# A change to a kernel

A Trainium2 kernel in raw Bass. Each change is traced through the code before it is run; then its result is given, and at the end why.

## The inputs

From the reference program:

~~~python
kernel_name = 'mk_adaln_ffn_d1_seqx_r4_f74301'
_drawn_inputs = setup_inputs
def setup_inputs(seed: int=0):
    np.random.seed(seed)
    _w = jnp.asarray
    def _rec_inputs():
        import jax
        import jax.numpy as jnp
        _rk = jax.random.key(seed)
        x = -1.394e-06 + 0.9999 * jax.random.normal(jax.random.fold_in(_rk, 1), (16, 256, 512), jnp.float32)
        _lenS = 256 - jax.random.randint(jax.random.fold_in(_rk, 7), (16,), 0, max(1, 256 // 4) + 1, jnp.int32)
        _lenS2 = 256 - jax.random.randint(jax.random.fold_in(_rk, 8), (16,), 0, max(1, 256 // 4) + 1, jnp.int32)
        cond_2048 = -0.00499425 + 1.0058 * jax.random.normal(jax.random.fold_in(_rk, 11), (16, 512), jnp.float32)
        return (x, cond_2048)
    x, cond_2048 = _rec_inputs()
    def _L0_cond_setup():
        import jax, jax.numpy as jnp
        import numpy as np
        B, T, D = (16, 128, 512)
        key = jax.random.key(seed)
        k0, k1, k2, k3 = jax.random.split(key, 4)
        scale = 1.0 / np.sqrt(D)
        return {'initial_state': jax.random.normal(k0, (B, D), jnp.float32), 'inputs': jax.random.normal(k1, (B, T, D), jnp.float32), 'W_ih': jax.random.normal(k2, (D, 3 * D), jnp.float32) * scale, 'W_hh': jax.random.normal(k3, (D, 3 * D), jnp.float32) * scale, 'b_ih': jnp.zeros((3 * D,), jnp.float32), 'b_hh': jnp.zeros((3 * D,), jnp.float32)}
    _L0_cond_all = _L0_cond_setup()
    _L0_cond_in = {k: v for k, v in _L0_cond_all.items() if k in ('W_ih', 'W_hh', 'b_ih', 'b_hh')}
    del _L0_cond_all
    def _L0_ffn_setup():
        import jax, jax.numpy as jnp
        import numpy as np
        IN_F, OUT_F = (512, 512)
        N_EXPERTS, RANK, TOP_K = (8, 128, 2)
        key = jax.random.key(seed)
        k_x, k_r, k_a, k_b = jax.random.split(key, 4)
        hidden_states = jax.random.normal(k_x, (4, 1024, IN_F), dtype=jnp.float32)
        router_w = jax.random.normal(k_r, (IN_F, N_EXPERTS), dtype=jnp.float32) * IN_F ** (-0.5)
        Wa = jax.random.normal(k_a, (N_EXPERTS, IN_F, RANK), dtype=jnp.float32) * IN_F ** (-0.5)
        Wb = jax.random.normal(k_b, (N_EXPERTS, RANK, OUT_F), dtype=jnp.float32) * RANK ** (-0.5)
        return {'hidden_states': hidden_states, 'router_w': router_w, 'Wa': Wa, 'Wb': Wb}
    _L0_ffn_all = _L0_ffn_setup()
    _L0_ffn_in = {k: v for k, v in _L0_ffn_all.items() if k in ('router_w', 'Wa', 'Wb')}
    del _L0_ffn_all
    return {'x': x, 'cond_2048': cond_2048, 'L0_cond_W_ih': _L0_cond_in['W_ih'], 'L0_cond_W_hh': _L0_cond_in['W_hh'], 'L0_cond_b_ih': _L0_cond_in['b_ih'], 'L0_cond_b_hh': _L0_cond_in['b_hh'], 'L0_ffn_router_w': _L0_ffn_in['router_w'], 'L0_ffn_Wa': _L0_ffn_in['Wa'], 'L0_ffn_Wb': _L0_ffn_in['Wb']}
def setup_inputs(seed=0):
    import zlib
    import numpy as np
    out = dict(_drawn_inputs(seed))
    spreads = {'L0_cond_b_ih': (0.0, 0.1), 'L0_cond_b_hh': (0.0, 0.1)}
    factors = {}
    for name, (base, spread) in spreads.items():
        noise = np.random.default_rng([zlib.crc32(name.encode()), seed]).standard_normal(out[name].shape)
        drawn = base * np.exp(spread * noise) if base else spread * noise
        out[name] = jnp.asarray(drawn.astype(out[name].dtype))
    for name, factor in factors.items():
        out[name] = (out[name] * factor).astype(out[name].dtype)
    return out
~~~

## The kernel

This version passes the check below. Lines that stand in the diff are not repeated here, as marked.

~~~python
from contextlib import ExitStack
import concourse.bass as bass
from concourse import mybir
F32 = mybir.dt.float32
F16 = mybir.dt.float16
BF16 = mybir.dt.bfloat16
U32 = mybir.dt.uint32
ALU = mybir.AluOpType
ACT = mybir.ActivationFunctionType
P = 128
PART_SCALE = 128.0
PROD_SCALE = PART_SCALE * PART_SCALE
TERMS = ((0, 0), (0, 1), (1, 0))
NORM_FLOOR = 1e-12
def wait(eng, sem, value):
    if isinstance(value, int) and value <= 0:
        return
    eng.wait_ge(sem, value)
def gru_moe_kernel(nc, x, cond, W_ih, W_hh, b_ih, b_hh, router_w, Wa, Wb, out):
    B, T, D = x.shape
    NE, _, R = Wa.shape
    K = D // P
    S = P // B
    NB = T // S
# ... lines 25 to 30 stand in the diff
            return ctx.enter_context(nc.sbuf_tensor(name, shape, dt))
        def ps(name, shape):
            return ctx.enter_context(nc.psum_tensor(name, shape, F32))
        def sem(name):
            return ctx.enter_context(nc.semaphore(name))
        whh32 = sb("whh32", [P, K, 3, K, P])
        wih32 = sb("wih32", [P, K, 3, K, P])
        wa32 = wih32[:, :, :, :, :].rearrange("p k g j c -> p (k g j c)")[:, 0:K * NE * R].rearrange(
            "p (k e r) -> p k e r", k=K, e=NE)
        wb32 = whh32[:, :, :, :, :].rearrange("p k g j c -> p (k g j c)")[:, 0:NE * D].rearrange(
            "p (e n) -> p e n", e=NE)
        rw32 = sb("rw32", [P, K, NE])
        whh = sb("whh", [P, 2, K, K, G], F16)
        wih = sb("wih", [P, 2, K, K, G], F16)
# ... lines 45 to 62 stand in the diff
        omz = sb("omz", [P, P])
        rhn = sb("rhn", [P, P])
# ... lines 65 to 70 stand in the diff
        sq2 = sb("sq2", [P, 2 * P])
        sqs = sb("sqs", [P, P])
        logit = sb("logit", [P, NE])
        ssum = sb("ssum", [P, 1])
        norm = sb("norm", [P, 1])
        normf = sb("normf", [P, 1])
        rnorm = sb("rnorm", [P, 1])
        top = sb("top", [P, 8])
        top_at = sb("top_at", [P, 8], U32)
        top_no = sb("top_no", [P, 8])
        gap = sb("gap", [P, 2])
        wt = sb("wt", [P, 2])
        wts = sb("wts", [P, 2])
        pick = sb("pick", [P, 2, NE])
        comb = sb("comb", [P, NE])
        y = sb("y", [P, 2, 2, P], F16)
        xres = sb("xres", [P, D])
# ... lines 88 to 109 stand in the diff
        xpart_done = sem("xpart_done")
        gates_done = sem("gates_done")
        rz_ready = sem("rz_ready")
        omz_ready = sem("omz_ready")
        rhn_ready = sem("rhn_ready")
        npre_ready = sem("npre_ready")
        n_ready = sem("n_ready")
        z_turned = sem("z_turned")
        v_ready = sem("v_ready")
        u_ready = sem("u_ready")
        u_turned = sem("u_turned")
        hhi_ready = sem("hhi_ready")
        h_ready = sem("h_ready")
        hlo_ready = sem("hlo_ready")
        hfhi_ready = sem("hfhi_ready")
        hflo_ready = sem("hflo_ready")
        sq_step = sem("sq_step")
        logits_done = sem("logits_done")
        ssum_done = sem("ssum_done")
        router_read = sem("router_read")
        top_step = sem("top_step")
        norm_ready = sem("norm_ready")
        rnorm_step = sem("rnorm_step")
        wt_ready = sem("wt_ready")
        comb_step = sem("comb_step")
        y_done = sem("y_done")
        yhi_ready = sem("yhi_ready")
        ylo_ready = sem("ylo_ready")
        o_done = sem("o_done")
# ... lines 139 to 171 stand in the diff
            def store(f):
# ... lines 173 to 195 stand in the diff
                store(i - 1)
            load_x(0, NB)
            load_residual(NB - 2)
            store(NB - 2)
            load_residual(NB - 1)
            store(NB - 1)
# ... lines 202 to 217 stand in the diff
                wait(pool, h_ready, (f + 1) * S + 1)
                h = hist[:, :, :, :].rearrange("p k s b -> p (k s b)")
                nc.gpsimd.tensor_tensor(sq[:, :], h, h, ALU.mult).then_inc(sq_step, 1)
                wait(pool, sq_step, f * SQ_STEPS + 1)
                nc.gpsimd.tensor_tensor(sq2[:, :], sq[:, 0:2 * P], sq[:, 2 * P:4 * P], ALU.add).then_inc(sq_step, 1)
                wait(pool, sq_step, f * SQ_STEPS + 2)
                wait(pool, ssum_done, f)
                nc.gpsimd.tensor_tensor(sqs[:, :], sq2[:, 0:P], sq2[:, P:2 * P], ALU.add).then_inc(sq_step, 1)
            def root(f):
                wait(pool, router_read, 2 * (f + 1))
                nc.gpsimd.tensor_tensor(norm[:, :], ssum[:, :], half_pow[:, :], ALU.pow).then_inc(norm_ready, 1)
            with pool.Fori(1, NB + 1) as i:
                square(i - 1)
# ... lines 231 to 242 stand in the diff
                wait(act, gates_done, n + 1)
                nc.scalar.activation(rz[:, :], g[:, P:3 * P], ACT.Sigmoid, scale=1 / PROD_SCALE).then_inc(rz_ready, 1)
                wait(act, rz_ready, n + 1)
                nc.scalar.activation(omz[:, :], rz[:, P:2 * P], ACT.Copy, scale=-PART_SCALE,
                                     bias=PART_SCALE).then_inc(omz_ready, 1)
                wait(act, npre_ready, n + 1)
                nc.scalar.activation(nn[:, :], npre[:, :], ACT.Tanh, scale=1 / PROD_SCALE).then_inc(n_ready, 1)
            def split_states(f):
                wait(act, h_ready, (f + 1) * S + 1)
                wait(act, y_done, f * NE)
                nc.scalar.activation(hf[:, 0, :, :], hist[:, :, :, :].rearrange("p k s b -> p k (s b)"),
                                     ACT.Copy).then_inc(hfhi_ready, 1)
            def split_y(m, e):
                wait(act, y_done, m + 1)
                wait(act, o_done, m - 1 if e else m)
                nc.scalar.activation(y[:, e % 2, 0, :], ybank[e % 2][:, 0:P], ACT.Copy,
                                     scale=1 / PART_SCALE).then_inc(yhi_ready, 1)
            def weigh(f):
                wait(act, rnorm_step, (f + 1) * RN_STEPS)
                wait(act, top_step, (f + 1) * TOP_STEPS)
                nc.scalar.activation(wt[:, :], gap[:, :], ACT.Sigmoid, scale=rnorm[:, :]).then_inc(wt_ready, 1)
            def block_of(i, gru=True, ffn=True):
                for s in range(S):
                    if s == 0 and ffn:
                        split_states(i - 1)
                    if gru:
                        gru_step(i * S + s, s)
                        if s == 5:
                            split_x(i + 1)
                    if not ffn:
                        split_weights(N_GRU_SPLITS + s)
                        if s == 7:
                            split_weights(N_GRU_SPLITS + 8)
                    if ffn:
                        if s <= 6:
                            split_y((i - 1) * NE + s, s)
                        if s == 1:
                            weigh(i - 1)
# ... lines 281 to 288 stand in the diff
                split_weights(n)
            block_of(0, ffn=False)
            with act.Fori(1, NB) as i:
                block_of(i)
# ... lines 293 to 302 stand in the diff
                q, q1 = s % 2, (s + 1) % 2
                wait(dve, rz_ready, n + 1)
# ... lines 305 to 319 stand in the diff
                    wait(dve, hfhi_ready, i)
                    wait(dve, hflo_ready, i)
                    wait(dve, sq_step, (i - 1) * SQ_STEPS + 1)
                nc.vector.tensor_tensor(hist[:, :, s, :], uTq, v[:, :, :], ALU.add).then_inc(h_ready, 1)
                wait(dve, h_ready, n + 2)
                wait(dve, hhi_ready, n + 2)
                nc.vector.tensor_tensor(st[:, q1, 1, :, B * q1:B * q1 + B], hist[:, :, s, :],
                                        st[:, q1, 0, :, B * q1:B * q1 + B], ALU.subtract).then_inc(hlo_ready, 1)
            def split_states(f):
                wait(dve, hfhi_ready, f + 1)
                nc.vector.tensor_tensor(hf[:, 1, :, :], hist[:, :, :, :].rearrange("p k s b -> p k (s b)"),
                                        hf[:, 0, :, :], ALU.subtract).then_inc(hflo_ready, 1)
            def split_y(m, e):
                wait(dve, yhi_ready, m + 1)
                nc.vector.scalar_tensor_tensor(out=y[:, e % 2, 1, :], in0=ybank[e % 2][:, 0:P],
                                               scalar=1 / PART_SCALE, in1=y[:, e % 2, 0, :],
                                               op0=ALU.mult, op1=ALU.subtract).then_inc(ylo_ready, 1)
            def rank_experts(f):
                wait(dve, logits_done, f + 1)
                wait(dve, ssum_done, f + 1)
                nc.vector.tensor_copy(logit[:, :], rbank[:, 0:NE]).then_inc(router_read, 1)
                wait(dve, router_read, 2 * f + 1)
                nc.vector.tensor_copy(ssum[:, :], rbank[:, NE:NE + 1]).then_inc(router_read, 1)
                nc.vector.max(top[:, :], logit[:, :]).then_inc(top_step, 1)
                t0 = f * TOP_STEPS
                wait(dve, top_step, t0 + 1)
                nc.vector.tensor_tensor(gap[:, 0:1], top[:, 0:1], top[:, 1:2], ALU.subtract).then_inc(top_step, 1)
                nc.vector.tensor_tensor(gap[:, 1:2], top[:, 1:2], top[:, 0:1], ALU.subtract).then_inc(top_step, 1)
                nc.vector.max_index(top_at[:, :], top[:, :], logit[:, :]).then_inc(top_step, 1)
                wait(dve, top_step, t0 + 4)
                nc.vector.tensor_copy(top_no[:, :], top_at[:, :]).then_inc(top_step, 1)
            def invert_norm(f):
                r0 = f * RN_STEPS
                wait(dve, norm_ready, f + 1)
                nc.vector.tensor_scalar(normf[:, :], norm[:, :], NORM_FLOOR * PART_SCALE, PART_SCALE,
                                        ALU.max, ALU.mult).then_inc(rnorm_step, 1)
                wait(dve, rnorm_step, r0 + 1)
                nc.vector.reciprocal(rnorm[:, :], normf[:, :]).then_inc(rnorm_step, 1)
            def combine(f):
                c0 = f * COMB_STEPS
                wait(dve, wt_ready, f + 1)
                nc.vector.tensor_scalar(wts[:, :], wt[:, :], 1 / PROD_SCALE, None, ALU.mult).then_inc(comb_step, 1)
                wait(dve, top_step, (f + 1) * TOP_STEPS)
                wait(dve, comb_step, c0 + 1)
                for t in range(2):
                    nc.vector.tensor_scalar(pick[:, t, :], expert_no[:, :], top_no[:, t:t + 1], wts[:, t:t + 1],
                                            ALU.is_equal, ALU.mult).then_inc(comb_step, 1)
                wait(dve, comb_step, c0 + 3)
# ... lines 368 to 374 stand in the diff
                    wait(dve, xres_loaded, 16 * (f + 1))
                if e == NE - 1:
                    wait(dve, out_sent, 16 * f)
                wait(dve, acc_done, m)
                nc.vector.scalar_tensor_tensor(out=(outb if e == NE - 1 else acc)[:, :], in0=bank[:, :],
                                               scalar=comb[:, e:e + 1], in1=(xres if e == 0 else acc)[:, :],
                                               op0=ALU.mult, op1=ALU.add).then_inc(acc_done, 1)
            def block_of(i, gru=True, ffn=True):
                f = i - 1
                for s in range(S):
                    if s == 0 and ffn:
# ... lines 386 to 391 stand in the diff
                        split_weights(N_GRU_SPLITS + s)
                        if s == 7:
                            split_weights(N_GRU_SPLITS + 8)
                    if ffn:
                        if s <= 6:
                            split_y(f * NE + s, s)
                        if s == 6:
                            split_y(f * NE + 7, 7)
                        if s == 0:
                            rank_experts(f)
                        if s == 1:
                            invert_norm(f)
                            combine(f)
                        if s >= 1:
# ... lines 406 to 431 stand in the diff
            split_x(0)
            for n in range(N_GRU_SPLITS):
                split_weights(n)
            block_of(0, ffn=False)
            with dve.Fori(1, NB) as i:
                block_of(i)
# ... lines 438 to 463 stand in the diff
                    mm.then_inc(xpart_done, 1)
            def state_part(n, s):
                g = gates[s // 2 % 2]
                for ph, pw in TERMS:
                    if pw == 0:
                        wait(pe, (hhi_ready, hlo_ready)[ph], n + 1)
                    for k in range(K):
                        for j in range(K):
                            mm = nc.tensor.matmul(g[32 * j:32 * j + 32, P:4 * P], st[:, s % 2, ph, k, :],
                                                  whh[:, pw, k, j, :], start=False, stop=True,
                                                  skip_group_check=True)
                mm.then_inc(gates_done, 1)
# ... lines 476 to 482 stand in the diff
                        mm = nc.tensor.matmul(rbank[:, 0:NE], hf[:, ph, k, :], rw[:, pw, k, :], start=(n == 0),
                                              stop=(n == 3 * K - 1), skip_group_check=True)
                        n += 1
                mm.then_inc(logits_done, 1)
            def sum_squares(f):
                wait(pe, sq_step, (f + 1) * SQ_STEPS)
                nc.tensor.matmul(rbank[:, NE:NE + 1], sqs[:, :], ones[:, :], start=False, stop=True,
                                 skip_group_check=True).then_inc(ssum_done, 1)
            def expert_down(f, e):
                m = f * NE + e
                wait(pe, ylo_ready, m - 1 if e else m)
                n = 0
                for k in range(K):
                    for ph, pw in TERMS:
                        mm = nc.tensor.matmul(ybank[e % 2][:, 0:P], wa[:, pw, k, e, :], hf[:, ph, k, :],
                                              start=(n == 0), stop=(n == 3 * K - 1))
                        n += 1
# ... lines 500 to 508 stand in the diff
                mm.then_inc(o_done, 1)
            def block_of(i, gru=True, ffn=True):
                f = i - 1
                for s in range(S):
                    n = i * S + s
                    if gru:
                        state_part(n, s)
                    if ffn:
                        if s == 0:
                            logits(f)
                        if s <= 6:
                            expert_down(f, s)
                        if s == 6:
                            expert_down(f, 7)
# ... lines 523 to 536 stand in the diff
                        if 1 <= s <= 6:
                            expert_up(f, s - 1)
# ... lines 539 to 554 stand in the diff
                block_of(i)
            block_of(NB, gru=False)
_INS = ['x', 'cond_2048', 'L0_cond_W_ih', 'L0_cond_W_hh', 'L0_cond_b_ih', 'L0_cond_b_hh', 'L0_ffn_router_w',
        'L0_ffn_Wa', 'L0_ffn_Wb']
def kernel(**inputs):
    import numpy as np
    import concourse.bacc as bacc
    from concourse.bass_utils import run_bass_kernel_spmd
    nc = bacc.Bacc("TRN2", target_bir_lowering=False, num_devices=1)
    arrays, args = {}, []
    for name in _INS:
        a = np.ascontiguousarray(inputs[name])
        arrays[f"in_{name}"] = a
        args.append(nc.dram_tensor(f"in_{name}", a.shape, mybir.dt.from_np(a.dtype), kind="ExternalInput").ap())
    shape = inputs['x'].shape
    args.append(nc.dram_tensor("out_0", shape, F32, kind="ExternalOutput").ap())
    gru_moe_kernel(nc, *args)
    return run_bass_kernel_spmd(nc, [arrays], core_ids=[0]).results[0]["out_0"]
~~~

## The check

Each version is built for the chip and then run in the instruction-level simulator with its race detector on. The run must end, and the outputs must be finite and agree with the reference within bounds. A version can fail by a data race, a semaphore race, a deadlock, NaN or inf, wrong values, a read of memory that it has not written, or a refusal by the build. The simulator fills memory that was never written with NaN and refuses most reads of bytes that still belong to an earlier tile.

## Change 1, to the kernel above

~~~diff
--- before.py
+++ after.py
@@ -25,6 +25,7 @@
     G = 3 * P
     assert B * 2 == 32 and R == P and D == K * P and K == 4 and NE == S == 8
     x_blocks = x.rearrange("b (n t) d -> n t b d", t=S)
+    x_parts = x.rearrange("b (n r q) (j c) -> n j q b r c", q=2, r=S // 2, j=K)
     out_blocks = out.rearrange("b (n t) d -> n t b d", t=S)
     with ExitStack() as ctx:
         def sb(name, shape, dt=F32):
@@ -45,18 +46,19 @@
         wa = sb("wa", [P, 2, K, NE, R], F16)
         wb = sb("wb", [P, 2, NE, D], F16)
         rw = sb("rw", [P, 2, K, NE], F16)
-        bias32 = sb("bias32", [2, K, 4, P])
-        bias_rest = sb("bias_rest", [2, K * 4 * P])
-        bias_part = sb("bias_part", [2, K * 4 * P], BF16)
-        bias_rows = sb("bias_rows", [P, K, 4 * P], BF16)
-        bias_ones = sb("bias_ones", [P, 32], BF16)
-        ident = sb("ident", [P, P])
+        bias32 = sb("bias32", [2 * K * 4, P])
+        bias_rest = sb("bias_rest", [2 * K * 4, 2, P])
+        bias_part = sb("bias_part", [2 * K * 4, 3, P], BF16)
+        bias_rows = sb("bias_rows", [P, 4 * P], BF16)
+        bias_sel = sb("bias_sel", [P, K, 32], BF16)
         ones = sb("ones", [P, 1])
         half_pow = sb("half_pow", [P, 1])
         expert_no = sb("expert_no", [P, NE])
-        cond_sb = sb("cond_sb", [B, D])
-        xin = sb("xin", [P, D])
-        xp = sb("xp", [P, 2, K, P], F16)
+        cond_sb = sb("cond_sb", [P, P])
+        cond_t = sb("cond_t", [P, K, 32])
+        xin = sb("xin", [P, S // 2, P])
+        xt = sb("xt", [P, S // 2, K, 32])
+        xp = sb("xp", [P, 2, S // 2, K, 32], F16)
         st = sb("st", [P, 2, 2, K, 32], F16)
         hist = sb("hist", [P, K, S, B])
         rz = sb("rz", [P, 2 * P])
@@ -65,6 +67,8 @@
         npre = sb("npre", [P, P])
         nn = sb("nn", [P, P])
         u = sb("u", [P, P])
+        zt = sb("zt", [P, K, 32])
+        ut = sb("ut", [P, K, 32])
         v = sb("v", [P, K, B])
         hf = sb("hf", [P, 2, K, P], F16)
         sq = sb("sq", [P, K * P])
@@ -88,22 +92,21 @@
         acc = sb("acc", [P, D])
         outb = sb("outb", [P, D])
         gates = [ps(f"gates{i}", [P, 4 * P]) for i in range(2)]
-        turned = ps("turned", [P, 4 * P])
-        xturn = ps("xturn", [P, 4 * P])
         ybank = [ps(f"ybank{i}", [P, 4 * P]) for i in range(2)]
-        obank = ps("obank", [P, 4 * P])
+        obank = [ps(f"obank{i}", [P, 4 * P]) for i in range(2)]
         rbank = ps("rbank", [P, 4 * P])
-        zT = turned[:, 0:P].rearrange("p (k c) -> p k c", c=32)
-        uT = turned[:, P:2 * P].rearrange("p (k c) -> p k c", c=32)
-        c0T = turned[:, 0:K * B].rearrange("p (k c) -> p k c", c=B)
         consts_ready = sem("consts_ready")
-        small_loaded = sem("small_loaded")
-        whh_loaded, wih_loaded, wa_loaded, wb_loaded = (sem(f"w{n}_loaded") for n in ("hh", "ih", "a", "b"))
+        cond_loaded = sem("cond_loaded")
+        bias_loaded = sem("bias_loaded")
+        bias_placed = sem("bias_placed")
+        whh_loaded = [sem(f"whh{k}_loaded") for k in range(K)]
+        wih_loaded = [sem(f"wih{k}_loaded") for k in range(K)]
+        wa_loaded, wb_loaded, rw_loaded = sem("wa_loaded"), sem("wb_loaded"), sem("rw_loaded")
         hi_split = sem("hi_split")
         weights_split = sem("weights_split")
         bias_step = sem("bias_step")
         xin_loaded = sem("xin_loaded")
-        c0_turned = sem("c0_turned")
+        cond_turned = sem("cond_turned")
         x_turned = sem("x_turned")
         xhi_ready = sem("xhi_ready")
         xlo_ready = sem("xlo_ready")
@@ -139,33 +142,35 @@
         acc_done = sem("acc_done")
         xres_loaded = sem("xres_loaded")
         out_sent = sem("out_sent")
-        N_CONST = 7
+        N_CONST = 8
         SQ_STEPS, TOP_STEPS, RN_STEPS, COMB_STEPS = 3, 5, 2, 4
+        N_XIN = 16 * 2 * K
         SPLITS = []
         for k in range(K):
             for g in range(3):
-                SPLITS.append((whh_loaded, whh32[:, k, g, :, :],
-                               [whh[:, p, k, :, g * P:(g + 1) * P] for p in range(2)]))
-        N_HH_SPLITS = len(SPLITS)
+                r0 = (g + 1) % 3 * P
+                SPLITS.append((wih_loaded[k], 16, wih32[:, k, g, :, :],
+                               [wih[:, p, k, :, r0:r0 + P] for p in range(2)]))
+        N_IH_SPLITS = len(SPLITS)
         for k in range(K):
             for g in range(3):
-                r0 = (g + 1) % 3 * P
-                SPLITS.append((wih_loaded, wih32[:, k, g, :, :],
-                               [wih[:, p, k, :, r0:r0 + P] for p in range(2)]))
+                SPLITS.append((whh_loaded[k], 16, whh32[:, k, g, :, :],
+                               [whh[:, p, k, :, g * P:(g + 1) * P] for p in range(2)]))
         N_GRU_SPLITS = len(SPLITS)
-        SPLITS.append((small_loaded, rw32[:, :, :], [rw[:, p, :, :] for p in range(2)]))
+        SPLITS.append((rw_loaded, 16 * K, rw32[:, :, :], [rw[:, p, :, :] for p in range(2)]))
+        for k in range(K):
+            SPLITS.append((wa_loaded, 16 * K * K, wa32[:, k, :, :], [wa[:, p, k, :, :] for p in range(2)]))
         for e in range(0, NE, 2):
-            SPLITS.append((wb_loaded, wb32[:, e:e + 2, :], [wb[:, p, e:e + 2, :] for p in range(2)]))
-        for k in range(K):
-            SPLITS.append((wa_loaded, wa32[:, k, :, :], [wa[:, p, k, :, :] for p in range(2)]))
-        LOADED = {whh_loaded: 16, wih_loaded: 16, small_loaded: 16 * 8, wb_loaded: 16, wa_loaded: 16 * K}
-        N_SMALL = 16 * 8
+            SPLITS.append((wb_loaded, 16, wb32[:, e:e + 2, :], [wb[:, p, e:e + 2, :] for p in range(2)]))
         block = ctx.enter_context(nc.Block())
         @block.sync
         def _(sp):
             def load_x(blk, n):
                 wait(sp, x_turned, n)
-                sp.dma_start(xin[:, :], x_blocks[blk]).then_inc(xin_loaded, 16)
+                for j in range(K):
+                    for q in range(2):
+                        p0 = 32 * j + B * q
+                        sp.dma_start(xin[p0:p0 + B, :, :], x_parts[blk, j, q]).then_inc(xin_loaded, 16)
             def load_residual(f):
                 wait(sp, acc_done, f * NE)
                 sp.dma_start(xres[:, :], x_blocks[f]).then_inc(xres_loaded, 16)
@@ -173,23 +178,35 @@
                 wait(sp, acc_done, (f + 1) * NE)
                 sp.dma_start(out_blocks[f], outb[:, :]).then_inc(out_sent, 16)
             load_x(0, 0)
-            sp.dma_start(cond_sb[:, :], cond).then_inc(small_loaded, 16)
-            sp.dma_start(whh32[:, :, :, :, :].rearrange("p k g j c -> p k (g j c)"),
-                         W_hh.rearrange("(k p) n -> p k n", p=P)).then_inc(whh_loaded, 16)
-            wait(sp, consts_ready, N_CONST)
             for row, b, gs in ((0, b_ih, ((0, 1), (1, 2), (2, 0))), (1, b_hh, ((0, 1), (1, 2), (2, 3)))):
                 for g, region in gs:
-                    sp.dma_start(bias32[row:row + 1, :, region, :],
-                                 b[g * D:(g + 1) * D].rearrange("(a j c) -> a j c", a=1, c=P)
-                                 ).then_inc(small_loaded, 16)
-            sp.dma_start(rw32[:, :, :], router_w.rearrange("(k p) e -> p k e", p=P)).then_inc(small_loaded, 16)
+                    wait(sp, consts_ready, 1)
+                    r0 = row * 4 * K + region
+                    sp.dma_start(bias32[r0:r0 + 4 * (K - 1) + 1:4, :],
+                                 b[g * D:(g + 1) * D].rearrange("(j c) -> j c", c=P)).then_inc(bias_loaded, 16)
+            wait(sp, consts_ready, 2)
+            for j in range(K):
+                sp.dma_start(cond_sb[32 * j:32 * j + B, :], cond[:, j * P:(j + 1) * P]).then_inc(cond_loaded, 16)
+            wait(sp, bias_step, 5)
+            wait(sp, consts_ready, 3)
+            for n in range(3):
+                for row in range(2):
+                    r0, s0 = 2 * n + row, row * 4 * K
+                    for j in range(K):
+                        sp.dma_start(bias_rows[6 * j + r0:6 * j + r0 + 1, :], bias_part[s0 + 4 * j:s0 + 4 * j + 4, n, :]).then_inc(bias_placed, 16)
+            for k in range(K):
+                for j in range(K):
+                    d0 = j * P + k * 32
+                    sp.dma_start(rw32[32 * j:32 * j + 32, k, :], router_w[d0:d0 + 32, :]).then_inc(rw_loaded, 16)
             load_x(1, 1)
-            wait(sp, weights_split, N_HH_SPLITS)
+            wait(sp, weights_split, N_IH_SPLITS)
+            for k in range(K):
+                for j in range(K):
+                    d0 = j * P + k * 32
+                    sp.dma_start(wa32[32 * j:32 * j + 32, k, :, :],
+                                 Wa[:, d0:d0 + 32, :].rearrange("e p r -> p e r")).then_inc(wa_loaded, 16)
+            wait(sp, weights_split, N_GRU_SPLITS)
             sp.dma_start(wb32, Wb.rearrange("e r n -> r e n")).then_inc(wb_loaded, 16)
-            wait(sp, weights_split, N_GRU_SPLITS)
-            for k in range(K):
-                sp.dma_start(wa32[:, k, :, :], Wa[:, k * P:(k + 1) * P, :].rearrange("e p r -> p e r")
-                             ).then_inc(wa_loaded, 16)
             with sp.Fori(1, NB - 1) as i:
                 load_x(i + 1, i + 1)
                 load_residual(i - 1)
@@ -202,16 +219,21 @@
             wait(sp, out_sent, 16 * NB)
         @block.gpsimd
         def _(pool):
-            nc.gpsimd.memset(bias32[:, :, :, :], 0.0).then_inc(consts_ready, 1)
-            nc.gpsimd.memset(bias_rows[:, :, :], 0.0).then_inc(consts_ready, 1)
-            nc.gpsimd.memset(bias_ones[:, :], PROD_SCALE).then_inc(consts_ready, 1)
+            nc.gpsimd.memset(bias32[:, :], 0.0).then_inc(consts_ready, 1)
+            nc.gpsimd.memset(cond_sb[:, :], 0.0).then_inc(consts_ready, 1)
+            nc.gpsimd.memset(bias_rows[:, :], 0.0).then_inc(consts_ready, 1)
+            nc.gpsimd.memset(bias_sel[:, :, :], PROD_SCALE).then_inc(consts_ready, 1)
             nc.gpsimd.memset(st[:, :, :, :, :], 0.0).then_inc(consts_ready, 1)
             nc.gpsimd.memset(ones[:, :], 1.0).then_inc(consts_ready, 1)
             nc.gpsimd.memset(half_pow[:, :], 0.5).then_inc(consts_ready, 1)
-            nc.gpsimd.memset(ident[:, :], 0.0).then_inc(consts_ready, 1)
-            pool.wait_ge(consts_ready, N_CONST)
-            nc.gpsimd.affine_select(out=ident[:, :], in_=ident[:, :], compare_op=ALU.not_equal, fill=1.0,
-                                    base=0, pattern=[[-1, P]], channel_multiplier=1).then_inc(consts_ready, 1)
+            pool.wait_ge(consts_ready, 7)
+            nc.gpsimd.affine_select(out=bias_sel[:, :, :], in_=bias_sel[:, :, :], compare_op=ALU.is_ge, fill=0.0,
+                                    base=0, pattern=[[-6, K], [0, 32]], channel_multiplier=1
+                                    ).then_inc(consts_ready, 1)
+            pool.wait_ge(consts_ready, 8)
+            nc.gpsimd.affine_select(out=bias_sel[:, :, :], in_=bias_sel[:, :, :], compare_op=ALU.is_ge, fill=0.0,
+                                    base=5, pattern=[[6, K], [0, 32]], channel_multiplier=-1
+                                    ).then_inc(consts_ready, 1)
             nc.gpsimd.iota(expert_no[:, :], pattern=[[1, NE]], base=0, channel_multiplier=0,
                            allow_small_or_imprecise_dtypes=True).then_inc(consts_ready, 1)
             def square(f):
@@ -231,12 +253,16 @@
                 root(i - 1)
         @block.scalar
         def _(act):
-            act.dma_start(wih32[:, :, :, :, :].rearrange("p k g j c -> p k (g j c)"),
-                          W_ih.rearrange("(k p) n -> p k n", p=P)).then_inc(wih_loaded, 16)
+            for w32, w, loaded in ((wih32, W_ih, wih_loaded), (whh32, W_hh, whh_loaded)):
+                rows = w.rearrange("(j k c) n -> k j c n", j=K, k=K)
+                for k in range(K):
+                    act.dma_start(w32[:, k, :, :, :].rearrange("p g j c -> p (g j c)"), rows[k]
+                                  ).then_inc(loaded[k], 16)
             def split_x(n):
                 wait(act, x_turned, n + 1)
                 wait(act, xpart_done, n * S // 2)
-                nc.scalar.activation(xp[:, 0, :, :].rearrange("p k c -> p (k c)"), xturn[:, :], ACT.Copy,
+                nc.scalar.activation(xp[:, 0].rearrange("p r k c -> p (r k c)"),
+                                     xt[:, :, :, :].rearrange("p r k c -> p (r k c)"), ACT.Copy,
                                      scale=PART_SCALE).then_inc(xhi_ready, 1)
             def gru_step(n, s):
                 g = gates[s // 2 % 2]
@@ -281,8 +307,8 @@
                         if s == 6:
                             split_y((i - 1) * NE + 7, 7)
             def split_weights(n):
-                loaded, src, (hi, _) = SPLITS[n]
-                wait(act, loaded, LOADED[loaded])
+                loaded, count, src, (hi, _) = SPLITS[n]
+                wait(act, loaded, count)
                 nc.scalar.activation(hi, src, ACT.Copy, scale=PART_SCALE).then_inc(hi_split, 1)
             split_x(0)
             for n in range(N_GRU_SPLITS):
@@ -293,10 +319,17 @@
             block_of(NB, gru=False)
         @block.vector
         def _(dve):
+            def turn_x(n):
+                wait(dve, xin_loaded, N_XIN * (n + 1))
+                wait(dve, xhi_ready, n)
+                wait(dve, xlo_ready, n)
+                nc.vector.transpose(xt[:, :, :, :].rearrange("p r k c -> p (r k c)"),
+                                    xin[:, :, :].rearrange("p r c -> p (r c)")).then_inc(x_turned, 1)
             def split_x(n):
                 wait(dve, xhi_ready, n + 1)
-                nc.vector.scalar_tensor_tensor(out=xp[:, 1, :, :].rearrange("p k c -> p (k c)"), in0=xturn[:, :],
-                                               scalar=PART_SCALE, in1=xp[:, 0, :, :].rearrange("p k c -> p (k c)"),
+                nc.vector.scalar_tensor_tensor(out=xp[:, 1].rearrange("p r k c -> p (r k c)"),
+                                               in0=xt[:, :, :, :].rearrange("p r k c -> p (r k c)"),
+                                               scalar=PART_SCALE, in1=xp[:, 0].rearrange("p r k c -> p (r k c)"),
                                                op0=ALU.mult, op1=ALU.subtract).then_inc(xlo_ready, 1)
             def gru_step(n, s, i, ffn):
                 g = gates[s // 2 % 2]
@@ -305,15 +338,18 @@
                 nc.vector.tensor_tensor(rhn[:, :], rz[:, 0:P], g[:, 3 * P:4 * P], ALU.mult).then_inc(rhn_ready, 1)
                 wait(dve, rhn_ready, n + 1)
                 nc.vector.tensor_tensor(npre[:, :], rhn[:, :], g[:, 0:P], ALU.add).then_inc(npre_ready, 1)
+                nc.vector.transpose(zt[:, :, :].rearrange("p k c -> p (k c)"), rz[:, P:2 * P]).then_inc(z_turned, 1)
                 wait(dve, z_turned, n + 1)
-                nc.vector.tensor_tensor(v[:, :, :], zT[:, :, B * q:B * q + B], hist[:, :, (s - 1) % S, :],
+                nc.vector.tensor_tensor(v[:, :, :], zt[:, :, B * q:B * q + B], hist[:, :, (s - 1) % S, :],
                                         ALU.mult).then_inc(v_ready, 1)
                 wait(dve, omz_ready, n + 1)
                 wait(dve, n_ready, n + 1)
                 nc.vector.tensor_tensor(u[:, :], omz[:, :], nn[:, :], ALU.mult).then_inc(u_ready, 1)
+                wait(dve, u_ready, n + 1)
+                nc.vector.transpose(ut[:, :, :].rearrange("p k c -> p (k c)"), u[:, :]).then_inc(u_turned, 1)
                 wait(dve, v_ready, n + 1)
                 wait(dve, u_turned, n + 1)
-                uTq = uT[:, :, B * q:B * q + B]
+                uTq = ut[:, :, B * q:B * q + B]
                 nc.vector.tensor_tensor(st[:, q1, 0, :, B * q1:B * q1 + B], uTq, v[:, :, :],
                                         ALU.add).then_inc(hhi_ready, 1)
                 if s == 0 and ffn:
@@ -368,7 +404,7 @@
                 nc.vector.tensor_tensor(comb[:, :], pick[:, 0, :], pick[:, 1, :], ALU.add).then_inc(comb_step, 1)
             def add_expert(f, e):
                 m = f * NE + e
-                bank = rbank if e == NE - 1 else obank
+                bank = obank[e % 2]
                 wait(dve, o_done, m + 1)
                 if e == 0:
                     wait(dve, comb_step, (f + 1) * COMB_STEPS)
@@ -386,6 +422,8 @@
                         split_states(f)
                     if gru:
                         gru_step(i * S + s, s, i, ffn)
+                        if s == 4:
+                            turn_x(i + 1)
                         if s == 5:
                             split_x(i + 1)
                     if not ffn:
@@ -406,26 +444,32 @@
                             add_expert(f, s - 1)
                         if s == 7:
                             add_expert(f, 7)
-            dve.wait_ge(small_loaded, N_SMALL)
-            dve.wait_ge(consts_ready, N_CONST + 2)
-            rows = bias_rows[:, :, :].rearrange("p k c -> p (k c)")
-            src = bias32[:, :, :, :].rearrange("p j g c -> p (j g c)")
-            for n in range(3):
-                nc.vector.tensor_copy(bias_part[:, :], src).then_inc(bias_step, 1)
-                dve.wait_ge(bias_step, 3 * n + 1)
-                nc.vector.tensor_copy(rows[32 * n:32 * n + 2, :], bias_part[:, :]).then_inc(bias_step, 1)
-                nc.vector.tensor_tensor(bias_rest[:, :], src, bias_part[:, :], ALU.subtract).then_inc(bias_step, 1)
-                dve.wait_ge(bias_step, 3 * n + 3)
-                src = bias_rest[:, :]
-            dve.wait_ge(c0_turned, 1)
-            nc.vector.tensor_scalar(hist[:, :, S - 1, :], c0T, PART_SCALE, None, ALU.mult).then_inc(h_ready, 1)
+            dve.wait_ge(bias_loaded, 16 * 6)
+            nc.vector.tensor_copy(bias_part[:, 0, :], bias32[:, :]).then_inc(bias_step, 1)
+            dve.wait_ge(bias_step, 1)
+            nc.vector.tensor_tensor(bias_rest[:, 0, :], bias32[:, :], bias_part[:, 0, :], ALU.subtract
+                                    ).then_inc(bias_step, 1)
+            dve.wait_ge(bias_step, 2)
+            nc.vector.tensor_copy(bias_part[:, 1, :], bias_rest[:, 0, :]).then_inc(bias_step, 1)
+            dve.wait_ge(bias_step, 3)
+            nc.vector.tensor_tensor(bias_rest[:, 1, :], bias_rest[:, 0, :], bias_part[:, 1, :], ALU.subtract
+                                    ).then_inc(bias_step, 1)
+            dve.wait_ge(bias_step, 4)
+            nc.vector.tensor_copy(bias_part[:, 2, :], bias_rest[:, 1, :]).then_inc(bias_step, 1)
+            dve.wait_ge(cond_loaded, 16 * K)
+            nc.vector.transpose(cond_t[:, :, :].rearrange("p k c -> p (k c)"), cond_sb[:, :]).then_inc(cond_turned, 1)
+            dve.wait_ge(cond_turned, 1)
+            nc.vector.tensor_scalar(hist[:, :, S - 1, :], cond_t[:, :, 0:B], PART_SCALE, None, ALU.mult
+                                    ).then_inc(h_ready, 1)
             dve.wait_ge(h_ready, 1)
+            dve.wait_ge(consts_ready, 5)
             nc.vector.tensor_copy(st[:, 0, 0, :, 0:B], hist[:, :, S - 1, :]).then_inc(hhi_ready, 1)
             dve.wait_ge(hhi_ready, 1)
             nc.vector.tensor_tensor(st[:, 0, 1, :, 0:B], hist[:, :, S - 1, :], st[:, 0, 0, :, 0:B],
                                     ALU.subtract).then_inc(hlo_ready, 1)
+            turn_x(0)
             def split_weights(n):
-                _, src, (hi, lo) = SPLITS[n]
+                _, _, src, (hi, lo) = SPLITS[n]
                 wait(dve, hi_split, n + 1)
                 nc.vector.scalar_tensor_tensor(out=lo, in0=src, scalar=PART_SCALE, in1=hi, op0=ALU.mult,
                                                op1=ALU.subtract).then_inc(weights_split, 1)
@@ -438,26 +482,19 @@
             block_of(NB, gru=False)
         @block.tensor
         def _(pe):
-            def turn_x(n):
-                wait(pe, xin_loaded, 16 * (n + 1))
-                wait(pe, xlo_ready, n)
-                for k in range(K):
-                    mm = nc.tensor.transpose(xturn[:, k * P:(k + 1) * P], xin[:, k * P:(k + 1) * P], ident[:, :])
-                mm.then_inc(x_turned, 1)
             def x_half(pair, half, blk):
                 g = gates[pair % 2]
                 if half == 0:
                     if pair % (S // 2) == 0:
                         wait(pe, xhi_ready, blk + 1)
                         wait(pe, xlo_ready, blk + 1)
-                    for j in range(K):
-                        nc.tensor.matmul(g[32 * j:32 * j + 32, :], bias_ones[:, :], bias_rows[:, j, :],
-                                         start=True, stop=False, skip_group_check=True)
-                c = 32 * (pair % (S // 2))
+                    nc.tensor.matmul(g[:, :], bias_sel[:, :, :].rearrange("p j c -> p (j c)"), bias_rows[:, :],
+                                     start=True, stop=False, skip_group_check=True)
+                r = pair % (S // 2)
                 for k in range(2 * half, 2 * half + 2):
                     for ph, pw in TERMS:
                         for j in range(K):
-                            mm = nc.tensor.matmul(g[32 * j:32 * j + 32, 0:G], xp[:, ph, k, c:c + 32],
+                            mm = nc.tensor.matmul(g[32 * j:32 * j + 32, 0:G], xp[:, ph, r, k, :],
                                                   wih[:, pw, k, j, :], start=False, stop=False,
                                                   skip_group_check=True)
                 if half == 1:
@@ -476,7 +513,7 @@
             def logits(f):
                 wait(pe, hfhi_ready, f + 1)
                 wait(pe, hflo_ready, f + 1)
-                wait(pe, acc_done, f * NE)
+                wait(pe, router_read, 2 * f)
                 n = 0
                 for k in range(K):
                     for ph, pw in TERMS:
@@ -500,9 +537,9 @@
                 mm.then_inc(y_done, 1)
             def expert_up(f, e):
                 m = f * NE + e
-                bank = rbank if e == NE - 1 else obank
+                bank = obank[e % 2]
                 wait(pe, ylo_ready, m + 1)
-                wait(pe, acc_done, m - 1 if e == NE - 1 else m)
+                wait(pe, acc_done, m - 1 if e else m)
                 for n, (ph, pw) in enumerate(TERMS):
                     mm = nc.tensor.matmul(bank[:, :], y[:, e % 2, ph, :], wb[:, pw, e, :], start=(n == 0),
                                           stop=(n == 2))
@@ -523,14 +560,7 @@
                         if s == 7:
                             expert_up(f, 6)
                     if gru:
-                        wait(pe, rz_ready, n + 1)
-                        nc.tensor.transpose(turned[:, 0:P], rz[:, P:2 * P], ident[:, :]).then_inc(z_turned, 1)
-                        if s == 4:
-                            turn_x(i + 1)
                         x_half(s // 2 + 1, s % 2, i + 1)
-                        wait(pe, v_ready, n + 1)
-                        wait(pe, u_ready, n + 1)
-                        nc.tensor.transpose(turned[:, P:2 * P], u[:, :], ident[:, :]).then_inc(u_turned, 1)
                     if ffn:
                         if s == 0:
                             sum_squares(f)
@@ -539,16 +569,11 @@
                         if s == 7:
                             expert_up(f, 7)
             pe.wait_ge(consts_ready, N_CONST + 2)
-            pe.wait_ge(xin_loaded, 16)
-            pe.wait_ge(small_loaded, N_SMALL)
-            for k in range(K):
-                mm = nc.tensor.transpose(turned[:, k * B:(k + 1) * B], cond_sb[:, k * P:(k + 1) * P], ident[0:B, 0:B])
-            mm.then_inc(c0_turned, 1)
-            turn_x(0)
-            pe.wait_ge(bias_step, 9)
-            pe.wait_ge(weights_split, N_GRU_SPLITS)
+            pe.wait_ge(bias_placed, 16 * 6 * K)
+            pe.wait_ge(weights_split, N_IH_SPLITS)
             x_half(0, 0, 0)
             x_half(0, 1, 0)
+            pe.wait_ge(weights_split, N_GRU_SPLITS)
             block_of(0, ffn=False)
             pe.wait_ge(weights_split, len(SPLITS))
             with pe.Fori(1, NB) as i:
~~~

### Trace

1. Hunks in diff order.
 - `x_parts` is added: index order n, j, q, b, r, c.
 - Buffers: bias staging is reshaped, `bias_sel`, `cond_t`, `xt`, `zt` and `ut` appear, `ident` goes, and `xin` and `xp` change layout.
 - PSUM: `turned` and `xturn` go and `obank` becomes two banks.
 - Semaphores: `small_loaded` splits into `cond_loaded`, `bias_loaded` and `rw_loaded`; `bias_placed` is new; each W_ih and W_hh chunk gets its own semaphore.
 - `SPLITS` is reordered (W_ih first) and carries a count per entry.
 - SP: loads of x, cond, `rw32` and `wa32` are cut into pieces.
 - Pool: memsets and two selects. ACT: weight DMAs per k.
 - DVE: `turn_x` and transposes of z, u and cond. PE: one bias matmul; transposes and their waits go; new bank waits in `logits` and `expert_up`.

2. Feature layout. `xin[32j+16q+b, r, c]` holds feature 128j+c at time 8n+2r+q. A transpose in 32x32 blocks puts feature 128j+32k+c' at `xt[32j+c', r, k, 16q+b]`. The Trainium skill (VectorE) says the engine transposes 32x32 blocks independently, which is what is needed. W rows `"(j k c) n -> k j c n"` give partition 32j+c, chunk k, feature 128j+32k+c. `d0 = j * P + k * 32` agrees for `Wa` and `router_w`. `zt`, `ut` and `cond_t` land in the same layout because row block j, column c of each source is unit 128j+c. The values agree.

3. Bias. `bias32` partition row\*16+4j+region is filled by six DMAs, total 96, and `dve.wait_ge(bias_loaded, 16 * 6)` takes the total. The zero regions come from the first memset, and `wait(sp, consts_ready, 1)` orders it. Row 6j+2n+row of `bias_rows` receives four regions of 128, which is 512 elements. There are 3\*2\*4 = 24 DMAs, 384 increments, equal to `16 * 6 * K`. The selects keep p-6j >= 0 and 5+6j-p >= 0, so column block j sums rows 6j to 6j+5. The source operand is 4x128 and the destination 1x512; element counts match, and whether the builder compares shapes is not shown.

4. Constants. Seven memsets, two selects and the iota make 10 = `N_CONST + 2`. `st` is the fifth, which `dve.wait_ge(consts_ready, 5)` covers. Does DVE still have an order after the iota when it reads `expert_no`? PE waits for 10 before any work, and DVE waits `logits_done` from PE before `combine`, so yes.

5. x pipeline. Each `load_x` is eight DMAs, 128 increments, and `N_XIN` is 16\*2\*4 = 128. Load n starts after `x_turned` n, so totals never mix. `turn_x(n)` waits for `xhi_ready` and `xlo_ready` n before overwriting `xt`. First trip: `turn_x(0)` needs 128. Block 0, s=4 needs 256 from `load_x(1, 1)`. Last gru block 31 needs 33 loads, and `load_x(0, NB)` supplies the 33rd. PE at s=6 waits for `xlo_ready` from DVE s=5, which needs `xpart_done` 4(i+1), already met by pair 3 at s=5. No cycle appears.

6. Removed PE waits. At even s, `x_half` restarts the other gate bank, last read in step n-1. `state_part(n)` precedes it on PE and waits for `hlo_ready` n+1, which follows `npre`, Tanh, `u` and h of step n-1. The sigmoid is in the same chain. `zt`, `u` and `ut` are each read only after `z_turned`, `u_ready` and `u_turned`, and are rewritten after `v_ready`, `hhi_ready` and `h_ready` of the step before.

7. Expert banks. `expert_up(f, e)` writes `obank[e % 2]`, last read by expert e-2, whose increment makes `acc_done` m-1. For e=0 the wait is m, for e=1 it is 8f; both cover the last reader. `add_expert` of e-1 reads the other bank. `logits` waits `router_read` 2f, so both copies out of `rbank` are finished, and its `start` clears the bits before `sum_squares` writes column NE. Seven banks are used of eight. SBUF shrinks on balance.

8. Weight staging. W_ih is split first: `weights_split` 12 frees `wih32`, which `wa32` aliases. `weights_split` 24 frees `whh32` for `wb32`. PE waits 12 before `x_half(0, 0, 0)` and 24 before `block_of(0, ffn=False)`. The W chunks have one DMA and count 16 each. `wa` has 4\*4 = 16 DMAs, 256 increments, and count `16 * K * K` = 256. `wb` is one DMA, count 16.

9. The same sum for the router. SP runs `for k in range(K): for j in range(K):` and issues `rw32[32 * j:32 * j + 32, k, :]` with `.then_inc(rw_loaded, 16)` each time: 16 DMAs, 256 increments. The entry is `SPLITS.append((rw_loaded, 16 * K, rw32[:, :, :], ...))`, a count of 64. `split_weights(24)` on ACT runs `wait(act, loaded, count)` with 64, then reads all of `rw32`.

10. Can another line close this? SP goes on to `load_x(1, 1)` and to waits on `weights_split`, none of which waits for `rw_loaded`. PE and DVE do not wait on it either; DVE reads `rw32` behind `hi_split` only. So twelve or more of the sixteen pieces may be unlanded as far as any wait shows. In time the DMAs are probably long finished at block 0, s=0, so NaN is unlikely to show.

11. Which kind? The sixteen DMAs are in flight together with no wait between them. The Trainium skill (DMA) states that completion is not FIFO per issuing engine, and warns that DMAs sharing one semaphore let engine increments of a later one fill the count. The value 64 can thus be met by any mix of the 256 increments. The wait itself is ambiguous, and it is met before the read of `rw32` that it fails to protect.

12. Weighing. Layout, banks, bias and loop order hold. The certain fault is the count 64 against 256 on `rw_loaded`. The forecast is a semaphore race at ACT's wait; the unordered read of `rw32` right after it is a data race and the second candidate.

Verdict before the run: it fails with a semaphore race (chance of passing: 5 in 100).

### Result

The version failed with a semaphore race.

~~~text
SemaphoreRace: Activation (I-340) waits for semaphore $114 rw_loaded >= 64, which can be met by SP (I-103) (incremented it to 16), SP (I-104) (incremented it to 32), SP (I-105) (incremented it to 48), SP (I-106) (incremented it to 64) and also by SP (I-115) (incremented it to 208), SP (I-116) (incremented it to 224), SP (I-117) (incremented it to 240), SP (I-118) (incremented it to 256): on hardware the wait may pass after either.
~~~

## Trying a fix

Steps 9 and 11 found this: Activation (I-340) waits rw_loaded >= 64, the `16 * K` in `SPLITS`, while SP's sixteen pieces, I-103 to I-118, take the semaphore to 256. The repair must supply that total; the printed `wa_loaded` count already has it.

~~~diff
--- before.py
+++ after.py
@@ -158,5 +158,5 @@
                                [whh[:, p, k, :, g * P:(g + 1) * P] for p in range(2)]))
         N_GRU_SPLITS = len(SPLITS)
-        SPLITS.append((rw_loaded, 16 * K, rw32[:, :, :], [rw[:, p, :, :] for p in range(2)]))
+        SPLITS.append((rw_loaded, 16 * K * K, rw32[:, :, :], [rw[:, p, :, :] for p in range(2)]))
         for k in range(K):
             SPLITS.append((wa_loaded, 16 * K * K, wa32[:, k, :, :], [wa[:, p, k, :, :] for p in range(2)]))
~~~

At 256 every piece of `rw32` must have landed before ACT reads it, and DVE follows through `hi_split`. SP issues all sixteen before it waits for anything that `split_weights(24)` gates, so no deadlock is expected. The other printed load totals were recounted: 128 per x block, 96, 64, 384 and 256. A second fault in the removed PE waits or the new layout could still have been hidden, though none was found. Chance of passing: 88 in 100.

The patched version passed the check.

The pass confirms that 256 is the right count and that no second fault shows behind it in this check; the patched version was not run on a chip. The patch cures the fault and adds no order beyond the need, since ACT reads all of `rw32` and needs all sixteen pieces. It gives up no part of the change, and the printed code shows no other place to mend.

## Why change 1 failed

The rule: a wait for a count below the total is safe only if each increment it leaves out is ordered after the wait or after the increments it counts. The sixteen DMAs have no such order, since, by the Trainium skill (DMA), completion is not FIFO per issuing engine. Before the change `small_loaded` was awaited at its full total, `16 * 8`.

A chip is exposed too, since the wait allows ACT, and DVE behind `hi_split`, to read router rows that have not landed. Whether stale bytes would actually be read was not run.

The trace in hindsight. Steps 9 to 11 decided it, and they hold.

Step 4 holds on `st`: Pool runs its memsets in the order written, so the wait for 5 is met only once the fifth, `st`, is complete. The message does not object to it, and the patched version passes with it.

Step 3 left open whether the 4x128 source against a 1x512 destination is accepted; the build of both versions settles that. The data race that step 12 named second, the read of `rw32`, is removed in the patched version by the same count.

To carry over. When one load is cut into several DMAs on one semaphore, recount the DMAs over every loop level and check that the consumer waits for the full sum of the DMAs that may be in flight together. A smaller count names a particular piece only where the increments it leaves out are ordered after the wait or after the increments it counts.
